# A change to a kernel

A Trainium2 kernel in Tile for eight cores. Each change is traced through the code before it is run; then its result is given, and at the end why.

## The inputs

From the reference program:

~~~python
kernel_name = 'mk_recurrent_d1_jaxref_r8_38261d'
~~~

The reference program's inputs, by name, type and shape, before any split over the cores:

~~~text
L0_attn_x: bfloat16 [16, 256, 128]
L0_attn_W_el: bfloat16 [128, 24]
L0_attn_b_el: bfloat16 [24]
L0_attn_W_le: bfloat16 [24, 128]
L0_attn_b_le: bfloat16 [128]
L0_ffn_router_w: bfloat16 [64, 128]
L0_ffn_e_bias: bfloat16 [64]
L0_ffn_Wg: bfloat16 [64, 128, 64]
L0_ffn_Wu: bfloat16 [64, 128, 64]
L0_ffn_Wd: bfloat16 [64, 64, 128]
L0_ffn_SWg: bfloat16 [128, 128]
L0_ffn_SWu: bfloat16 [128, 128]
L0_ffn_SWd: bfloat16 [128, 128]
~~~

## The kernel

This version passes the check below.

~~~python
import ml_dtypes
import numpy as np
import concourse.bass as bass
import concourse.tile as tile
from concourse import mybir
from concourse.libnrt import PhysicalAddress, get_dma_mask_from_physical, logical_to_physical_core_id
F32 = mybir.dt.float32
BF16 = mybir.dt.bfloat16
ACTF = mybir.ActivationFunctionType
ALU = mybir.AluOpType
AX = mybir.AxisListType
T = 512
NCH = 4
NH = 2
TH = T // NH
NB = 4
EB = 64 // NB
Q = 128 // EB
JJ = 64 // Q
_A = np.array([[1, 1, 1, 0, 1, 1, 1, 0, 0, 0, 1, 1], [1, 1, 0, 1, 1, 1, 0, 0, 0, 1, 1, 0], [1, 0, 1, 1, 1, 0, 0, 0, 1, 1, 0, 1], [0, 1, 1, 1, 0, 0, 0, 1, 1, 0, 1, 1], [0, 0, 0, 0, 1, 1, 1, 1, 1, 1, 1, 1], [1, 1, 1, 1, 0, 0, 0, 0, 0, 0, 0, 0], [0, 0, 0, 0, 1, 1, 1, 1, 0, 0, 0, 0], [1, 1, 0, 0, 1, 1, 0, 0, 1, 1, 0, 0], [1, 0, 1, 0, 1, 0, 1, 0, 1, 0, 1, 0], [0, 1, 0, 1, 0, 1, 0, 1, 0, 1, 0, 1], [1, 0, 0, 1, 1, 0, 0, 1, 1, 0, 0, 1], [0, 1, 1, 0, 0, 1, 1, 0, 0, 1, 1, 0]], dtype=np.float32)
def input_shard_spec():
    return {"L0_attn_x": (("core_a", "core_b", "hbm"), None, None)}
def _constants():
    n = np.arange(128)
    rows = []
    weight = []
    kk = []
    for k in range(65):
        rows.append(np.cos(2 * np.pi * k * n / 128))
        weight.append(0.0 if k == 0 else 1.0 if k == 64 else 2.0)
        kk.append(k / 128)
    for k in range(1, 64):
        rows.append(np.sin(2 * np.pi * k * n / 128))
        weight.append(2.0)
        kk.append(k / 128)
    basis = np.stack(rows)
    scaled = -basis * (np.array(weight) / 128)[:, None]
    ka = np.array(kk) + 1e-8
    c1 = np.stack([1 + 0.5 * ka, -1 - 0.1 * ka**2], 1)
    c2 = np.stack([ka - np.pi, np.pi / 2 + ka], 1)
    sgn = np.tile(np.array([[0.2, -0.2]]), (128, 1))
    scs = np.array([2, 4, 8, 16, 32])
    lx = np.log(scs.astype(np.float64))
    den = 5 * np.sum(lx * lx) - np.sum(lx) ** 2
    ws = -(5 * lx - np.sum(lx)) / den
    k1 = np.arange(1024).reshape(128, 8) + 1
    dl = np.where(k1 > 1, np.log(k1) - np.log(np.maximum(k1 - 1, 1)), 0.0)
    wk = ws[None, :, None] * dl[:, None, :]
    parts = dict(
        kvals=k1,
        wk=wk.reshape(128, 40),
        c1=c1,
        c2=c2,
        sgn=sgn,
        basis=basis,
        scaled=scaled,
    )
    off, o = {}, 0
    for k, v in parts.items():
        off[k] = (o, v.shape[1])
        o += v.shape[1]
    cm = np.concatenate(list(parts.values()), 1).astype(np.float32)
    ht = np.zeros((128, 12))
    ht[:24, :12] = np.concatenate([_A.T, np.eye(12)], axis=1).T
    rep = np.zeros((128, 64, Q))
    rep[np.arange(64), np.arange(64), :] = 1.0
    cb = np.concatenate([ht, rep.reshape(128, -1)], 1).astype(ml_dtypes.bfloat16)
    return cm, off, cb
class Kernel:
    def __init__(self, tc, ins, outs):
        self.tc, self.ins, self.out = tc, ins, outs[0]
        nc = self.nc = tc.nc
        self.V, self.S, self.G, self.PE = nc.vector, nc.scalar, nc.gpsimd, nc.tensor
    def run(self):
        tc = self.tc
        with (
            tc.tile_pool(name="const", bufs=1) as self.cp,
            tc.tile_pool(name="rot", bufs=6) as self.rp,
            tc.psum_pool(name="ps", bufs=1) as self.pp,
            tc.psum_pool(name="pgu", bufs=5) as self.pgu,
            tc.psum_pool(name="pa", bufs=1) as self.pa,
        ):
            every = self.every = self.cp.tile([128, NH, 8, TH], BF16, name="every")
            dall = self.dall = self.cp.tile([128, 8, 1], F32, name="dall")
            self.V.memset(every[:], 0.0)
            with tc.collective(replica_groups=[list(range(8))], shared_outs=[every[:], dall[:]], sems=NH + 1) as cc:
                self.cc = cc
                self.load()
                with tc.manual_schedule(engines={mybir.EngineType.PE, mybir.EngineType.DVE, mybir.EngineType.Activation, mybir.EngineType.Pool}):
                    self.norm()
                    self.experts()
                self.store()
    def sb(self, shape, dt, name):
        return self.cp.tile(shape, dt, name=name)
    def ps(self, shape, dt, name):
        return self.pp.tile(shape, dt, name=name, tag="ps")
    def gu(self, shape, dt, name):
        return self.pgu.tile(shape, dt, name=name, tag="gu")
    def K(self, name, p=128):
        o, w = self.co[name]
        return self.cst[:p, o : o + w]
    def load(self):
        nc, ins, G, S = self.nc, self.ins, self.G, self.S
        x = ins["L0_attn_x"]
        cm, self.co, cb = _constants()
        idn = nc.inline_tensor(np.eye(128).astype(ml_dtypes.bfloat16), "idn")
        cmain = nc.inline_tensor(cm, "cmain")
        cbf = nc.inline_tensor(cb, "cbf")
        sb = self.sb
        self.ident = sb([128, 128], BF16, "ident")
        self.x8 = sb([8, 128], BF16, "x8")
        self.rw = sb([64, 128], BF16, "rw")
        self.xs = sb([128, NCH, 128], BF16, "xs")
        self.cst = sb([128, cm.shape[1]], F32, "cst")
        self.bf = sb([128, cb.shape[1]], BF16, "bf")
        self.wel = sb([128, 24], F32, "wel")
        self.nbel = sb([128, 24], F32, "nbel")
        self.ebias = sb([128, 64], F32, "ebias")
        self.wle = sb([25, 128], BF16, "wle")
        self.wg = [sb([128, EB, 64], BF16, f"wg{b}") for b in range(NB)]
        self.wu = [sb([128, EB, 64], BF16, f"wu{b}") for b in range(NB)]
        self.wd = [sb([128, JJ, 128], BF16, f"wd{b}") for b in range(NB)]
        self.swg = sb([128, 128], BF16, "swg")
        self.swu = sb([128, 128], BF16, "swu")
        self.swd = sb([128, 128], BF16, "swd")
        def lw(q, b, k):
            es = slice(b * EB, (b + 1) * EB)
            if k == "d":
                q.dma_start(out=self.wd[b][:], in_=ins["L0_ffn_Wd"][es].rearrange("e (q j) h -> (e q) j h", q=Q))
            else:
                t, n = (self.wg, "L0_ffn_Wg") if k == "g" else (self.wu, "L0_ffn_Wu")
                q.dma_start(out=t[b][:], in_=ins[n][es].rearrange("e h i -> h e i"))
        q, a = nc.sync, nc.scalar
        xflat = x[:, :, :].rearrange("b s h -> (b s) h")
        q.dma_start(out=self.xs[:], in_=xflat.rearrange("(p c) h -> p c h", c=NCH))
        a.dma_start(out=self.ident[:], in_=idn[:, :])
        a.dma_start(out=self.rw[:], in_=ins["L0_ffn_router_w"][:, :])
        G.dma_start(out=self.x8[:], in_=x[0, 0:8, :])
        G.dma_start(out=self.ebias[:], in_=ins["L0_ffn_e_bias"][:].unsqueeze(0).to_broadcast([128, 64]))
        G.dma_start(out=self.wel[:], in_=ins["L0_attn_W_el"][:, :])
        G.dma_start(out=self.nbel[:], in_=ins["L0_attn_b_el"][:].unsqueeze(0).to_broadcast([128, 24]))
        lw(q, 0, "g")
        q.dma_start(out=self.swg[:], in_=ins["L0_ffn_SWg"][:, :])
        q.dma_start(out=self.swu[:], in_=ins["L0_ffn_SWu"][:, :])
        lw(q, 0, "u")
        q.dma_start(out=self.cst[:], in_=cmain[:, :])
        q.dma_start(out=self.bf[:], in_=cbf[:, :])
        q.dma_start(out=self.swd[:], in_=ins["L0_ffn_SWd"][:, :])
        lw(q, 0, "d")
        for k in "gud":
            lw(q, 1, k)
        q.dma_start(out=self.wle[0:24, :], in_=ins["L0_attn_W_le"][:, :])
        q.dma_start(out=self.wle[24:25, :], in_=ins["L0_attn_b_le"][:].unsqueeze(0))
        for b in (2, 3):
            for k in "gud":
                lw(q, b, k)
    def split3(self, E, src, out, tmp):
        E.tensor_copy(out[0], src)
        E.tensor_tensor(tmp, src, out[0], ALU.subtract)
        E.tensor_copy(out[1], tmp)
        E.tensor_tensor(out[2], tmp, out[1], ALU.subtract)
    def norm(self):
        V, S, G, PE, sb, ps = self.V, self.S, self.G, self.PE, self.sb, self.gu
        xs, ident = self.xs, self.ident
        bits = self.bits = sb([128, NCH, 25], BF16, "bits")
        G.memset(bits[:], 1.0)
        ones = sb([128, 128], BF16, "ones16")
        V.memset(ones[:], 1.0)
        self.onesf = sb([128, 128], F32, "onesf")
        G.memset(self.onesf[:], 1.0)
        st = sb([128, NCH, 6], F32, "st")
        mv = sb([128, NCH, 2], F32, "mv")
        rs = self.rs = sb([128, NCH], F32, "rs")
        st8 = sb([8, 6], F32, "st8")
        mv8 = sb([8, 2], F32, "mv8")
        rs8 = sb([8, 2], F32, "rs8")
        V.memset(rs8[:], -0.5)
        acc8 = sb([8, 5], F32, "acc8")
        cnt8 = sb([8, 5], F32, "cnt8")
        V.memset(acc8[:], 0.0)
        V.memset(cnt8[:], 0.0)
        ebh = self.ebh = sb([128, 64], F32, "ebh")
        G.tensor_scalar(ebh[:], self.ebias[:], 0.5, None, ALU.add)
        G.tensor_scalar(self.nbel[:], self.nbel[:], -1.0, None, ALU.mult)
        S.preload_act_table(ACTF.Sqrt)
        pxt = ps([128, NCH, 128], BF16, "pxt")
        xt = self.xt = sb([128, NCH, 128], BF16, "xt")
        for c in range(NCH):
            PE.transpose(pxt[:, c, :], xs[:, c, :], ident[:])
        for c in range(NCH):
            V.bn_stats(st[:, c, :], xs[:, c, :])
        for c in range(NCH):
            V.bn_aggr(mv[:, c, :], st[:, c, :])
        prw = ps([128, 64], BF16, "prw")
        PE.transpose(prw[:], self.rw[:], ident[0:64, 0:64])
        rwt = sb([128, 64], BF16, "rwt")
        S.copy(rwt[:], prw[:])
        S.copy(xt[:], pxt[:])
        pws = ps([128, 64], F32, "pws")
        PE.matmul(pws[:], lhsT=ones[:], rhs=rwt[:], start=True, stop=True)
        nws = sb([128, 64], F32, "nws")
        V.tensor_scalar(rs[:], mv[:, :, 1], 1e-5, None, ALU.add)
        S.activation(rs[:], rs[:], ACTF.Sqrt)
        S.preload_act_table(ACTF.Silu)
        V.bn_stats(st8[:], self.x8[:])
        V.tensor_scalar(nws[:], pws[:], -1.0, None, ALU.mult)
        V.bn_aggr(mv8[:], st8[:])
        G.tensor_scalar(mv8[:, 1:2], mv8[:, 1:2], 1e-5, None, ALU.add)
        G.tensor_tensor(rs8[:, 0:1], mv8[:, 1:2], rs8[:, 1:2], ALU.pow)
        plg = ps([128, NCH, 64], F32, "plg")
        for c in range(NCH):
            PE.matmul(plg[:, c, :], lhsT=xt[:, c, :], rhs=rwt[:], start=True, stop=True)
        lg = sb([128, NCH, 64], F32, "lg")
        def logit(c):
            V.scalar_tensor_tensor(lg[:, c, :], nws[:], mv[:, c, 0:1], plg[:, c, :], ALU.mult, ALU.add)
        logit(0)
        V.reciprocal(rs[:], rs[:])
        logit(1)
        xn = sb([128, NCH, 128], BF16, "xn")
        pxb = ps([128, T], BF16, "pxb")
        rsh = sb([128, NCH], F32, "rsh")
        th = self.th = sb([128, NCH, 64], F32, "th")
        V.tensor_scalar(rsh[:], rs[:], 0.5, None, ALU.mult)
        for c in range(NCH):
            if c > 1:
                logit(c)
            S.activation(th[:, c, :], lg[:, c, :], ACTF.Tanh, scale=rsh[:, c : c + 1])
            V.tensor_scalar(xn[:, c, :], xs[:, c, :], mv[:, c, 0:1], rs[:, c : c + 1], ALU.subtract, ALU.mult)
            PE.transpose(pxb[:, c * 128 : (c + 1) * 128], xn[:, c, :], ident[:])
        sc = self.sc = sb([128, NCH, 64], F32, "sc")
        S.activation(sc[:], th[:], ACTF.Copy, scale=0.5, bias=0.5)
        xb = self.xb = sb([128, T], BF16, "xb")
        V.tensor_copy(xb[:], pxb[:])
        xn8 = self.xn8 = sb([8, 128], F32, "xn8")
        V.tensor_scalar(xn8[:], self.x8[:], mv8[:, 0:1], rs8[:, 0:1], ALU.subtract, ALU.mult)
        self.acc8, self.cnt8 = acc8, cnt8
        self.box = [(1, 4), (1, 16), (1, 64), (2, 128), (8, 128)]
        self.junk = [sb([8, 128], F32, f"junk{k}") for k in range(5)]
    def route(self, fill):
        V, S, G, PE, sb, ps = self.V, self.S, self.G, self.PE, self.sb, self.gu
        th = self.th
        sc = self.sc
        sfc = sb([128, NCH, 8, 8], F32, "sfc")
        V.scalar_tensor_tensor(sfc[:].rearrange("p c g k -> p c (g k)"), th[:], 0.5, self.ebh[:].unsqueeze(1).to_broadcast([128, NCH, 64]), ALU.mult, ALU.add)
        fill()
        a = sfc[:].rearrange("p c g k -> p (c g) k")
        NG = NCH * 8
        h1 = sb([128, NG, 4], F32, "h1")
        l1 = sb([128, NG, 4], F32, "l1")
        V.tensor_tensor(h1[:], a[:, :, 0:4], a[:, :, 4:8], ALU.max)
        V.tensor_tensor(l1[:], a[:, :, 0:4], a[:, :, 4:8], ALU.min)
        fill()
        h2 = sb([128, NG, 2], F32, "h2")
        m2 = sb([128, NG, 2], F32, "m2")
        l2 = sb([128, NG, 2], F32, "l2")
        V.tensor_tensor(h2[:], h1[:, :, 0:2], h1[:, :, 2:4], ALU.max)
        V.tensor_tensor(m2[:], h1[:, :, 0:2], h1[:, :, 2:4], ALU.min)
        V.tensor_tensor(l2[:], l1[:, :, 0:2], l1[:, :, 2:4], ALU.max)
        fill()
        V.tensor_tensor(l2[:], l2[:], m2[:], ALU.max)
        fill()
        h3 = sb([128, NG, 1], F32, "h3")
        m3 = sb([128, NG, 1], F32, "m3")
        l3 = sb([128, NG, 1], F32, "l3")
        V.tensor_tensor(h3[:], h2[:, :, 0:1], h2[:, :, 1:2], ALU.max)
        V.tensor_tensor(m3[:], h2[:, :, 0:1], h2[:, :, 1:2], ALU.min)
        V.tensor_tensor(l3[:], l2[:, :, 0:1], l2[:, :, 1:2], ALU.max)
        fill()
        V.tensor_tensor(l3[:], l3[:], m3[:], ALU.max)
        fill()
        gs = sb([128, NCH, 8], F32, "gs")
        V.tensor_tensor(gs[:].rearrange("p c (g o) -> p (c g) o", o=1), h3[:], l3[:], ALU.add)
        fill()
        g8 = sb([128, NCH, 8], F32, "g8")
        for c in range(NCH):
            V.max(g8[:, c, :], gs[:, c, :])
        fill()
        V.memset(g8[:, :, 4:8], 3e38)
        fill()
        gr = sb([128, NCH, 8], F32, "gr")
        for c in range(NCH):
            V.match_replace(gr[:, c, :], g8[:, c, :], gs[:, c, :], -1e30)
        fill()
        mk = sb([128, NCH, 64], F32, "mk")
        V.scalar_tensor_tensor(
            mk[:].rearrange("p c (g k) -> p (c g) k", k=8),
            gr[:].rearrange("p c (g o) -> p (c g) o", o=1).to_broadcast([128, NG, 8]),
            -1e30, a, ALU.is_equal, ALU.mult,
        )
        fill()
        e8 = sb([128, NCH, 8], F32, "e8")
        rp = sb([128, NCH, 64], F32, "rp")
        ws = sb([128, NCH, 64], F32, "ws")
        sm = sb([128, NCH], F32, "sm")
        cf = sb([128, NCH, 64], BF16, "cf")
        for c in range(NCH):
            V.max(e8[:, c, :], mk[:, c, :])
        for c in range(NCH):
            V.match_replace(rp[:, c, :], e8[:, c, :], mk[:, c, :], -1e30)
        for c in range(NCH):
            V.scalar_tensor_tensor(ws[:, c, :], rp[:, c, :], -1e30, sc[:, c, :], ALU.is_equal, ALU.mult, accum_out=sm[:, c : c + 1])
        fill()
        V.tensor_scalar(sm[:], sm[:], 1e-20, 0.4, ALU.add, ALU.mult)
        fill()
        V.reciprocal(sm[:], sm[:])
        fill()
        V.tensor_tensor(cf[:], ws[:], sm[:].unsqueeze(2).to_broadcast([128, NCH, 64]), ALU.mult)
        self.cf = cf
        c64 = sb([64, T], BF16, "c64")
        yield
        pct = self.pctile
        V.tensor_copy(c64[:], pct[:])
        yield
        self.ct = []
        for b in range(NB):
            pcr = ps([128, T], F32, "pcr")
            PE.matmul(pcr[:], lhsT=self.bf[0:64, 12 + b * 128 : 140 + b * 128], rhs=c64[:], start=True, stop=True)
            t = sb([128, T], BF16, f"ct{b}")
            if b == 0:
                V.tensor_copy(t[:], pcr[:])
            else:
                S.copy(t[:], pcr[:])
            self.ct.append(t)
            yield
    def pct(self):
        pct = self.pctile = self.gu([64, T], BF16, "pct")
        for c in range(NCH):
            self.PE.transpose(pct[:, c * 128 : (c + 1) * 128], self.cf[:, c, :], self.ident[:])
    def prefix(self):
        V, PE, sb, ps = self.V, self.PE, self.sb, self.ps
        for s, (n, w) in enumerate(self.box):
            V.scalar_tensor_tensor(
                self.junk[s][0:n, 0:w], self.xn8[0:n, 0:w], 4.0 ** -(s + 1), self.onesf[0:n, 0:w], ALU.mult, ALU.mult,
                accum_out=self.acc8[0:n, s : s + 1],
            )
            yield
    def steps(self):
        V, S, G, PE, sb, ps, K = self.V, self.S, self.G, self.PE, self.sb, self.ps, self.K
        xn8, ident, bf, cc = self.xn8, self.ident, self.bf, self.cc
        pmean = ps([8, 5], F32, "pmean")
        PE.matmul(pmean[:], lhsT=self.onesf[0:8, 0:8], rhs=self.acc8[:], start=True, stop=True)
        yield 10
        mean8 = sb([8, 5], F32, "mean8")
        V.tensor_copy(mean8[:], pmean[:])
        for s, (n, w) in enumerate(self.box):
            V.scalar_tensor_tensor(
                self.junk[s][0:n, 0:w], xn8[0:n, 0:w], mean8[0:n, s : s + 1], self.onesf[0:n, 0:w], ALU.is_gt, ALU.mult,
                accum_out=self.cnt8[0:n, s : s + 1],
            )
            if s == 3:
                yield 11
        yield 12
        pcnt = ps([128, 5], F32, "pcnt")
        PE.matmul(pcnt[:], lhsT=self.onesf[0:8, :], rhs=self.cnt8[:], start=True, stop=True)
        yield 13
        cge = sb([128, 5, 8], F32, "cge")
        V.tensor_tensor(cge[:], pcnt[:].unsqueeze(2).to_broadcast([128, 5, 8]), K("kvals").unsqueeze(1).to_broadcast([128, 5, 8]), ALU.is_ge)
        dpart = sb([128, 1], F32, "dpart")
        junk2 = sb([128, 40], F32, "junk2")
        V.scalar_tensor_tensor(
            junk2[:], cge[:].rearrange("p s k -> p (s k)"), 1.0, K("wk"), ALU.mult, ALU.mult, accum_out=dpart[:],
        )
        yield 14
        pd = ps([128, 1], F32, "pd")
        PE.matmul(pd[:], lhsT=self.onesf[:], rhs=dpart[:], start=True, stop=True)
        yield 15
        Dm = sb([128, 1], F32, "Dm")
        V.tensor_scalar(Dm[:], pd[:], 1.0, 2.0, ALU.max, ALU.min)
        inc = cc.remote_dma_broadcast_einops(self.dall[:], Dm[:], remote_sem=cc.sems[NH], repeat="R p f -> S p R f")
        yield 18
        cc.wait_inc(cc.sems[NH], inc, acquire=[self.dall[:]])
        yield 19
        D = self.dall[:, 0, :]
        ar = sb([128, 2], F32, "ar")
        V.scalar_tensor_tensor(ar[:], K("sgn"), D, K("c1"), ALU.mult, ALU.add)
        V.scalar_tensor_tensor(ar[:], ar[:], D, K("c2"), ALU.mult, ALU.add)
        sn = sb([128, 2], F32, "sn")
        S.activation(sn[:], ar[:], ACTF.Sin)
        yield 20
        R = sb([128, 1], F32, "R")
        V.tensor_tensor(R[:], sn[:, 0:1], sn[:, 1:2], ALU.mult)
        br = sb([128, 128], F32, "br")
        V.tensor_scalar(br[:], K("scaled"), R[:], None, ALU.mult)
        yield 21
        pC = ps([128, 128], F32, "pC")
        PE.matmul(pC[:], lhsT=br[:], rhs=K("basis"), start=True, stop=True)
        yield 22
        Cf = sb([128, 128], F32, "Cf")
        Cb = sb([128, 128], BF16, "Cb")
        S.copy(Cf[:], pC[:])
        S.copy(Cb[:], pC[:])
        yield 23
        pM = ps([128, 24], F32, "pM")
        PE.matmul(pM[:], lhsT=Cf[:], rhs=self.wel[:], start=True, stop=True)
        yield 24
        M = sb([128, 24], F32, "M")
        M3 = sb([128, 3, 24], BF16, "M3")
        mt = sb([128, 24], F32, "mt")
        S.copy(M[:], pM[:])
        self.split3(G, M[:], [M3[:, k, :] for k in range(3)], mt[:])
        yield 25
        plat = ps([128, NCH, 24], F32, "plat")
        for c in range(NCH):
            for k in range(3):
                PE.matmul(plat[:, c, :], lhsT=self.xt[:, c, :], rhs=M3[:, k, :], start=k == 0, stop=k == 2)
        yield 26
        bits = self.bits
        for c in range(NCH):
            V.scalar_tensor_tensor(bits[:, c, 0:24], plat[:, c, :], self.rs[:, c : c + 1], self.nbel[:], ALU.mult, ALU.is_gt)
        yield 27
        pb = ps([24, T], BF16, "pb")
        for c in range(NCH):
            PE.transpose(pb[:, c * 128 : (c + 1) * 128], bits[:, c, 0:24], ident[:])
        bt = sb([24, T], BF16, "bt")
        S.copy(bt[:], pb[:])
        yield 28
        psyn = ps([128, NCH, 12], F32, "psyn")
        for c in range(NCH):
            PE.matmul(psyn[:, c, :], lhsT=bt[:, c * 128 : (c + 1) * 128], rhs=bf[0:24, 0:12], start=True, stop=True)
        yield 28
        syn = sb([128, NCH, 12], F32, "syn")
        V.tensor_scalar(syn[:], psyn[:], 0.5, None, ALU.is_gt)
        wt = sb([128, NCH], F32, "wt")
        V.tensor_reduce(wt[:], syn[:], AX.X, ALU.add)
        fix = sb([128, NCH, 12], BF16, "fix")
        V.scalar_tensor_tensor(fix[:], wt[:].unsqueeze(2).to_broadcast([128, NCH, 12]), 3.5, syn[:], ALU.is_lt, ALU.mult)
        V.tensor_tensor(bits[:, :, 0:12], bits[:, :, 0:12], fix[:], ALU.not_equal)
        yield 29
        pb2 = ps([25, T], BF16, "pb2")
        for c in range(NCH):
            PE.transpose(pb2[:, c * 128 : (c + 1) * 128], bits[:, c, :], ident[:])
        bt2 = sb([25, T], BF16, "bt2")
        S.copy(bt2[:], pb2[:])
        yield 30
        pss = ps([128, T], F32, "pss")
        PE.matmul(pss[:], lhsT=Cb[:], rhs=self.xb[:], start=True, stop=False)
        PE.matmul(pss[:], lhsT=self.wle[:], rhs=bt2[:], start=False, stop=True)
        sT = self.sT = sb([128, T], BF16, "sT")
        S.copy(sT[:], pss[:])
        yield 100
    def experts(self):
        V, S, G, PE, sb, rp = self.V, self.S, self.G, self.PE, self.sb, self.rp
        acc = [self.pa.tile([128, TH], F32, name=f"acc{h}", tag=f"acc{h}") for h in range(NH)]
        units = [("s", 0, None)]
        units += [(b, j, None) for b in (0, 1) for j in range(JJ)]
        units += [(b, j, hf) for hf in range(NH) for b in (2, 3) for j in range(0, JJ, 2)]
        n = len(units)
        nd = [0] * NH
        total = 1 + NB * JJ
        early = 8
        sT, uT, tT, hT = {}, {}, {}, {}
        def gate(i):
            b, j, hf = units[i]
            g = self.gu([128, 512], F32, "g")
            up = self.gu([128, 512], F32, "u")
            for w, sw, o in ((self.wg, self.swg, g), (self.wu, self.swu, up)):
                if b == "s":
                    PE.matmul(o[:], lhsT=sw[:], rhs=self.xb[:], start=True, stop=True)
                    continue
                v = w[b][:].rearrange("h e (q j) -> h (e q) j", j=JJ)
                if hf is None:
                    PE.matmul(o[:], lhsT=v[:, :, j], rhs=self.xb[:], start=True, stop=True)
                else:
                    for k in range(2):
                        PE.matmul(o[:, k * TH : (k + 1) * TH], lhsT=v[:, :, j + k], rhs=self.xb[:, hf * TH : (hf + 1) * TH], start=True, stop=True)
            s = rp.tile([128, 512], BF16, name="s", tag="s", bufs=10)
            S.activation(s[:], g[:], ACTF.Silu)
            if i < 11 or i % 2:
                uc = rp.tile([128, 512], BF16, name="uc", tag="uc", bufs=10)
                S.copy(uc[:], up[:])
                up = uc
            sT[i], uT[i] = s, up
        def prod(E, i):
            t = rp.tile([128, 512], BF16, name="t", tag="t", bufs=14)
            E.tensor_tensor(t[:], uT[i][:], sT[i][:], ALU.mult)
            tT[i] = t
        def coef(E, i):
            b, j, hf = units[i]
            t = tT[i]
            if b == "s":
                hT[i] = t
                return
            h = rp.tile([128, 512], BF16, name="h", tag="h", bufs=12)
            if hf is None:
                E.tensor_tensor(h[:], t[:], self.ct[b][:], ALU.mult)
            else:
                E.tensor_tensor(
                    h[:].rearrange("p (k t) -> p k t", k=2), t[:].rearrange("p (k t) -> p k t", k=2),
                    self.ct[b][:, hf * TH : (hf + 1) * TH].unsqueeze(1).to_broadcast([128, 2, TH]), ALU.mult,
                )
            hT[i] = h
        def down(i):
            b, j, hf = units[i]
            for k in range(2):
                a = k if hf is None else hf
                w = self.swd[:] if b == "s" else self.wd[b][:, j if hf is None else j + k, :]
                nd[a] += 1
                PE.matmul(acc[a][:], lhsT=w, rhs=hT[i][:, k * TH : (k + 1) * TH], start=nd[a] == 1, stop=nd[a] == total)
        pre = self.prefix()
        route = self.route(lambda: next(pre, None))
        def warm():
            PE.matmul(acc[0][:], lhsT=self.ident[:], rhs=self.xb[:, 0:TH], start=True, stop=True)
        for i in range(4):
            gate(i)
            prod(G, i)
            warm()
        next(route)
        for i in range(4, early):
            gate(i)
            if i < 6:
                prod(G, i)
            warm()
        self.pct()
        prod(V, 6)
        next(route)
        steps = self.steps()
        at = next(steps)
        pool_h = [i for i in range(1, 31) if i % 8 in (0, 2, 3, 5, 6)]
        dve_h = [i for i in range(1, n) if i not in pool_h]
        ndown = 0
        coef(V, 0)
        for i in range(early, n + 4):
            if i < n:
                gate(i)
            if i in (8, 9, 11, 13):
                next(route)
            if i == early:
                prod(V, 7)
            if early < i <= n:
                prod(V, i - 1)
            quota = 2
            while dve_h and dve_h[0] <= i - 2 and quota:
                coef(V, dve_h.pop(0))
                quota -= 1
            while pool_h and pool_h[0] <= i - 2 and (len(pool_h) and pool_h[0] <= i - 2):
                coef(G, pool_h.pop(0))
                if i < 20:
                    break
            quota = 0 if i < 10 else 2 if i - ndown > 8 else 1
            while quota and ndown < n - 2:
                down(ndown)
                ndown += 1
                quota -= 1
                if ndown == 25:
                    self.final(0, acc[0])
            while at <= i:
                at = next(steps)
        while ndown < n:
            down(ndown)
            ndown += 1
        self.final(1, acc[1])
    def final(self, hf, acc):
        V, S, PE, sb, ps, tc, cc = self.V, self.S, self.PE, self.sb, self.ps, self.tc, self.cc
        gT = sb([128, TH], BF16, f"gT{hf}")
        S.activation(gT[:], acc[:], ACTF.Silu)
        nch = NCH // NH
        cs = slice(hf * nch, (hf + 1) * nch)
        fT = sb([128, TH], BF16, f"fT{hf}")
        V.tensor_tensor(fT[:], gT[:], self.sT[:, hf * TH : (hf + 1) * TH], ALU.mult)
        pf = ps([128, nch, 128], BF16, "pf")
        for c in range(nch):
            PE.transpose(pf[:, c, :], fT[:, c * 128 : (c + 1) * 128], self.ident[:])
        res = sb([128, nch, 128], BF16, f"res{hf}")
        V.tensor_tensor(res[:], pf[:], self.xs[:, cs, :], ALU.add)
        ov = self.ov = self.out[:, :, :].rearrange("b s h -> (b s) h").rearrange("(r p f c) h -> p r f (c h)", r=8, p=128, f=NH)
        self.nc.sync.dma_start(out=ov[:, 0, hf, :], in_=res[:].rearrange("p c h -> p (c h)"))
        for arm in tc.SwitchCoreId([mybir.EngineType.Pool]):
            base = arm.logical - arm.logical % 8
            rank = arm.logical % 8
            me = arm.pa
            dst = PhysicalAddress.from_phys(logical_to_physical_core_id(base, arm.node_id_4), node_id=arm.node_id_4)
            if rank == 0:
                if hf == 0:
                    cc.wait_entry_barrier(synchronizes=[self.every[:, hf]])
                    continue
                n = 0
                for r in range(1, 8):
                    src = logical_to_physical_core_id(base + r, arm.node_id_4)
                    n += bin(get_dma_mask_from_physical(src, dst.phys)).count("1")
                for f in range(NH):
                    cc.wait_inc(cc.sems[f], n, acquire=[self.every[:, f]])
            else:
                cc.remote_dma(
                    self.every[:, hf, rank, :], res[:].rearrange("p c h -> p (c h)"), remote_sem=cc.sems[hf],
                    pid=dst.pnc, routing_id=dst.rid,
                    dma_engine_mask=get_dma_mask_from_physical(me.phys, dst.phys),
                )
    def store(self):
        for hf in range(NH):
            q = (self.nc.sync, self.nc.scalar)[hf]
            q.dma_start(out=self.ov[:, 1:8, hf, :], in_=self.every[:, hf, 1:8, :])
def kernel(tc, ins, outs):
    Kernel(tc, ins, outs).run()
~~~

## The check

Each version is built for the chip and then run in the instruction-level simulator with its race detector on. The run must end, and the outputs must be finite and agree with the reference within bounds. A version can fail by a data race, a semaphore race, a deadlock, NaN or inf, wrong values, a read of memory that it has not written, or a refusal by the build. The simulator fills memory that was never written with NaN and refuses most reads of bytes that still belong to an earlier tile. Tile gives a tile its slot at its first write; tiles of one tag take their slots in the order in which the code first writes them, while other ready work may be reordered; a deadlock over slots is found when the kernel is built. The race detector takes semaphore waits and drains, with what follows from them, as order. Queue order serves between TensorE's matmuls and transposes, except in the row-tile case below; on another engine it does not order a compute instruction's write after an earlier compute instruction's read, whatever the distance. It also counts as data races, when nothing orders them, two engines on one PSUM bank and 32-partition quadrant, reads included; two matmuls from different row tiles of one tiling mode into one bank and quadrant; and two Pool instructions in which different Q7 cores both read or both write the same 16 partitions, the cores being counted from each operand's start partition. A wait on an engine's compute instruction covers its earlier compute instructions. Most reads of SBUF or PSUM bytes last written under another tensor's name are refused, padding included.

## Change 1, to the kernel above

~~~diff
--- before.py
+++ after.py
@@ -11,8 +11,8 @@
 AX = mybir.AxisListType
 T = 512
 NCH = 4
-NH = 2
-TH = T // NH
+PARTS = [(0, 384), (384, 512)]
+NH = len(PARTS)
 NB = 4
 EB = 64 // NB
 Q = 128 // EB
@@ -80,16 +80,15 @@
             tc.psum_pool(name="pgu", bufs=5) as self.pgu,
             tc.psum_pool(name="pa", bufs=1) as self.pa,
         ):
-            every = self.every = self.cp.tile([128, NH, 8, TH], BF16, name="every")
+            every = self.every = self.cp.tile([128, 8, T], BF16, name="every")
             dall = self.dall = self.cp.tile([128, 8, 1], F32, name="dall")
-            self.V.memset(every[:], 0.0)
+            self.V.memset(every[:, 1:8, :], 0.0)
             with tc.collective(replica_groups=[list(range(8))], shared_outs=[every[:], dall[:]], sems=NH + 1) as cc:
                 self.cc = cc
                 self.load()
-                with tc.manual_schedule(engines={mybir.EngineType.PE, mybir.EngineType.DVE, mybir.EngineType.Activation, mybir.EngineType.Pool}):
+                with tc.manual_schedule(engines={mybir.EngineType.PE, mybir.EngineType.DVE, mybir.EngineType.Activation, mybir.EngineType.Pool, mybir.EngineType.SP}):
                     self.norm()
                     self.experts()
-                self.store()
     def sb(self, shape, dt, name):
         return self.cp.tile(shape, dt, name=name)
     def ps(self, shape, dt, name):
@@ -134,7 +133,7 @@
         xflat = x[:, :, :].rearrange("b s h -> (b s) h")
         q.dma_start(out=self.xs[:], in_=xflat.rearrange("(p c) h -> p c h", c=NCH))
         a.dma_start(out=self.ident[:], in_=idn[:, :])
-        a.dma_start(out=self.rw[:], in_=ins["L0_ffn_router_w"][:, :])
+        q.dma_start(out=self.rw[:], in_=ins["L0_ffn_router_w"][:, :])
         G.dma_start(out=self.x8[:], in_=x[0, 0:8, :])
         G.dma_start(out=self.ebias[:], in_=ins["L0_ffn_e_bias"][:].unsqueeze(0).to_broadcast([128, 64]))
         G.dma_start(out=self.wel[:], in_=ins["L0_attn_W_el"][:, :])
@@ -194,8 +193,8 @@
         prw = ps([128, 64], BF16, "prw")
         PE.transpose(prw[:], self.rw[:], ident[0:64, 0:64])
         rwt = sb([128, 64], BF16, "rwt")
+        S.copy(xt[:], pxt[:])
         S.copy(rwt[:], prw[:])
-        S.copy(xt[:], pxt[:])
         pws = ps([128, 64], F32, "pws")
         PE.matmul(pws[:], lhsT=ones[:], rhs=rwt[:], start=True, stop=True)
         nws = sb([128, 64], F32, "nws")
@@ -312,16 +311,14 @@
         V.tensor_copy(c64[:], pct[:])
         yield
         self.ct = []
+        pcr = ps([128, T], F32, "pcr")
+        PE.matmul(pcr[:], lhsT=self.bf[0:EB, 12 : 140], rhs=c64[0:EB, :], start=True, stop=True)
         for b in range(NB):
-            pcr = ps([128, T], F32, "pcr")
-            PE.matmul(pcr[:], lhsT=self.bf[0:64, 12 + b * 128 : 140 + b * 128], rhs=c64[:], start=True, stop=True)
-            t = sb([128, T], BF16, f"ct{b}")
-            if b == 0:
-                V.tensor_copy(t[:], pcr[:])
-            else:
-                S.copy(t[:], pcr[:])
-            self.ct.append(t)
-            yield
+            self.ct.append(sb([128, T], BF16, f"ct{b}"))
+        V.tensor_copy(self.ct[0][:], pcr[:])
+        for b in range(1, NB):
+            self.nc.sync.dma_start(out=self.ct[b][:], in_=c64[b * EB : (b + 1) * EB, :].unsqueeze(1).to_broadcast([EB, Q, T]))
+        yield
     def pct(self):
         pct = self.pctile = self.gu([64, T], BF16, "pct")
         for c in range(NCH):
@@ -440,66 +437,69 @@
         yield 100
     def experts(self):
         V, S, G, PE, sb, rp = self.V, self.S, self.G, self.PE, self.sb, self.rp
-        acc = [self.pa.tile([128, TH], F32, name=f"acc{h}", tag=f"acc{h}") for h in range(NH)]
-        units = [("s", 0, None)]
-        units += [(b, j, None) for b in (0, 1) for j in range(JJ)]
-        units += [(b, j, hf) for hf in range(NH) for b in (2, 3) for j in range(0, JJ, 2)]
+        acc = [self.pa.tile([128, hi - lo], F32, name=f"acc{lo}", tag=f"acc{lo}") for lo, hi in PARTS]
+        units = [("s", [0], 0, T)]
+        units += [(b, [j], 0, T) for b in (0, 1, 2) for j in range(JJ)]
+        last_a = len(units) + JJ - 1
+        for lo, hi in PARTS:
+            k = 512 // (hi - lo)
+            units += [(3, list(range(j, j + k)), lo, hi) for j in range(0, JJ, k)]
         n = len(units)
-        nd = [0] * NH
+        nd = [0] * len(PARTS)
         total = 1 + NB * JJ
         early = 8
         sT, uT, tT, hT = {}, {}, {}, {}
         def gate(i):
-            b, j, hf = units[i]
-            g = self.gu([128, 512], F32, "g")
-            up = self.gu([128, 512], F32, "u")
-            for w, sw, o in ((self.wg, self.swg, g), (self.wu, self.swu, up)):
-                if b == "s":
-                    PE.matmul(o[:], lhsT=sw[:], rhs=self.xb[:], start=True, stop=True)
-                    continue
-                v = w[b][:].rearrange("h e (q j) -> h (e q) j", j=JJ)
-                if hf is None:
-                    PE.matmul(o[:], lhsT=v[:, :, j], rhs=self.xb[:], start=True, stop=True)
-                else:
-                    for k in range(2):
-                        PE.matmul(o[:, k * TH : (k + 1) * TH], lhsT=v[:, :, j + k], rhs=self.xb[:, hf * TH : (hf + 1) * TH], start=True, stop=True)
-            s = rp.tile([128, 512], BF16, name="s", tag="s", bufs=10)
+            b, js, lo, hi = units[i]
+            w, m = hi - lo, len(js)
+            g = self.gu([128, m * w], F32, "g")
+            up = self.gu([128, m * w], F32, "u")
+            for wt, sw, o in ((self.wg, self.swg, g), (self.wu, self.swu, up)):
+                for k, j in enumerate(js):
+                    lhs = sw[:] if b == "s" else wt[b][:].rearrange("h e (q j) -> h (e q) j", j=JJ)[:, :, j]
+                    PE.matmul(o[:, k * w : (k + 1) * w], lhsT=lhs, rhs=self.xb[:, lo:hi], start=True, stop=True)
+            s = rp.tile([128, m * w], BF16, name="s", tag="s", bufs=10)
             S.activation(s[:], g[:], ACTF.Silu)
             if i < 11 or i % 2:
-                uc = rp.tile([128, 512], BF16, name="uc", tag="uc", bufs=10)
+                uc = rp.tile([128, m * w], BF16, name="uc", tag="uc", bufs=10)
                 S.copy(uc[:], up[:])
                 up = uc
             sT[i], uT[i] = s, up
         def prod(E, i):
-            t = rp.tile([128, 512], BF16, name="t", tag="t", bufs=14)
+            t = rp.tile(list(sT[i].shape), BF16, name="t", tag="t", bufs=14)
             E.tensor_tensor(t[:], uT[i][:], sT[i][:], ALU.mult)
             tT[i] = t
         def coef(E, i):
-            b, j, hf = units[i]
+            b, js, lo, hi = units[i]
+            w, m = hi - lo, len(js)
             t = tT[i]
             if b == "s":
                 hT[i] = t
                 return
-            h = rp.tile([128, 512], BF16, name="h", tag="h", bufs=12)
-            if hf is None:
-                E.tensor_tensor(h[:], t[:], self.ct[b][:], ALU.mult)
+            h = rp.tile([128, m * w], BF16, name="h", tag="h", bufs=12)
+            if m == 1:
+                E.tensor_tensor(h[:], t[:], self.ct[b][:, lo:hi], ALU.mult)
             else:
                 E.tensor_tensor(
-                    h[:].rearrange("p (k t) -> p k t", k=2), t[:].rearrange("p (k t) -> p k t", k=2),
-                    self.ct[b][:, hf * TH : (hf + 1) * TH].unsqueeze(1).to_broadcast([128, 2, TH]), ALU.mult,
+                    h[:].rearrange("p (k t) -> p k t", k=m), t[:].rearrange("p (k t) -> p k t", k=m),
+                    self.ct[b][:, lo:hi].unsqueeze(1).to_broadcast([128, m, w]), ALU.mult,
                 )
             hT[i] = h
         def down(i):
-            b, j, hf = units[i]
-            for k in range(2):
-                a = k if hf is None else hf
-                w = self.swd[:] if b == "s" else self.wd[b][:, j if hf is None else j + k, :]
-                nd[a] += 1
-                PE.matmul(acc[a][:], lhsT=w, rhs=hT[i][:, k * TH : (k + 1) * TH], start=nd[a] == 1, stop=nd[a] == total)
+            b, js, lo, hi = units[i]
+            w = hi - lo
+            for k, j in enumerate(js):
+                lhs = self.swd[:] if b == "s" else self.wd[b][:, j, :]
+                for a, (pl, ph) in enumerate(PARTS):
+                    l, r = max(lo, pl), min(hi, ph)
+                    if l >= r:
+                        continue
+                    nd[a] += 1
+                    PE.matmul(acc[a][:], lhsT=lhs, rhs=hT[i][:, k * w + l - lo : k * w + r - lo], start=nd[a] == 1, stop=nd[a] == total)
         pre = self.prefix()
         route = self.route(lambda: next(pre, None))
         def warm():
-            PE.matmul(acc[0][:], lhsT=self.ident[:], rhs=self.xb[:, 0:TH], start=True, stop=True)
+            PE.matmul(acc[0][:, 0:256], lhsT=self.ident[:], rhs=self.xb[:, 0:256], start=True, stop=True)
         for i in range(4):
             gate(i)
             prod(G, i)
@@ -515,14 +515,14 @@
         next(route)
         steps = self.steps()
         at = next(steps)
-        pool_h = [i for i in range(1, 31) if i % 8 in (0, 2, 3, 5, 6)]
+        pool_h = [i for i in range(1, n - 3) if i % 8 in (0, 2, 3, 5, 6)]
         dve_h = [i for i in range(1, n) if i not in pool_h]
         ndown = 0
         coef(V, 0)
-        for i in range(early, n + 4):
+        for i in range(early, n + 6):
             if i < n:
                 gate(i)
-            if i in (8, 9, 11, 13):
+            if i == 8:
                 next(route)
             if i == early:
                 prod(V, 7)
@@ -532,62 +532,73 @@
             while dve_h and dve_h[0] <= i - 2 and quota:
                 coef(V, dve_h.pop(0))
                 quota -= 1
-            while pool_h and pool_h[0] <= i - 2 and (len(pool_h) and pool_h[0] <= i - 2):
+            while pool_h and pool_h[0] <= i - 2:
                 coef(G, pool_h.pop(0))
                 if i < 20:
                     break
+            while at <= i:
+                at = next(steps)
             quota = 0 if i < 10 else 2 if i - ndown > 8 else 1
-            while quota and ndown < n - 2:
+            while quota and ndown < n - 1 and ndown in hT:
                 down(ndown)
                 ndown += 1
                 quota -= 1
-                if ndown == 25:
-                    self.final(0, acc[0])
-            while at <= i:
-                at = next(steps)
+                if ndown == last_a + 1:
+                    fin = self.final(0, acc[0])
+                    next(fin)
+                elif ndown == last_a + 2:
+                    next(fin)
         while ndown < n:
             down(ndown)
             ndown += 1
-        self.final(1, acc[1])
-    def final(self, hf, acc):
-        V, S, PE, sb, ps, tc, cc = self.V, self.S, self.PE, self.sb, self.ps, self.tc, self.cc
-        gT = sb([128, TH], BF16, f"gT{hf}")
+        fin = self.final(1, acc[1])
+        next(fin)
+        next(fin)
+    def final(self, a, acc):
+        V, S, PE, sb, ps, tc, cc, q = self.V, self.S, self.PE, self.sb, self.ps, self.tc, self.cc, self.nc.sync
+        lo, hi = PARTS[a]
+        nch = (hi - lo) // 128
+        cs = slice(lo // 128, hi // 128)
+        gT = sb([128, hi - lo], BF16, f"gT{a}")
         S.activation(gT[:], acc[:], ACTF.Silu)
-        nch = NCH // NH
-        cs = slice(hf * nch, (hf + 1) * nch)
-        fT = sb([128, TH], BF16, f"fT{hf}")
-        V.tensor_tensor(fT[:], gT[:], self.sT[:, hf * TH : (hf + 1) * TH], ALU.mult)
+        fT = sb([128, hi - lo], BF16, f"fT{a}")
+        V.tensor_tensor(fT[:], gT[:], self.sT[:, lo:hi], ALU.mult)
+        yield
         pf = ps([128, nch, 128], BF16, "pf")
         for c in range(nch):
             PE.transpose(pf[:, c, :], fT[:, c * 128 : (c + 1) * 128], self.ident[:])
-        res = sb([128, nch, 128], BF16, f"res{hf}")
+        res = sb([128, nch, 128], BF16, f"res{a}")
         V.tensor_tensor(res[:], pf[:], self.xs[:, cs, :], ALU.add)
-        ov = self.ov = self.out[:, :, :].rearrange("b s h -> (b s) h").rearrange("(r p f c) h -> p r f (c h)", r=8, p=128, f=NH)
-        self.nc.sync.dma_start(out=ov[:, 0, hf, :], in_=res[:].rearrange("p c h -> p (c h)"))
+        resf = res[:].rearrange("p c h -> p (c h)")
+        ov = self.ov = self.out[:, :, :].rearrange("b s h -> (b s) h").rearrange("(r p c) h -> p r (c h)", r=8, p=128)
+        if a == 0:
+            q.dma_start(out=ov[:, 0, lo:hi], in_=resf)
         for arm in tc.SwitchCoreId([mybir.EngineType.Pool]):
             base = arm.logical - arm.logical % 8
             rank = arm.logical % 8
             me = arm.pa
             dst = PhysicalAddress.from_phys(logical_to_physical_core_id(base, arm.node_id_4), node_id=arm.node_id_4)
             if rank == 0:
-                if hf == 0:
-                    cc.wait_entry_barrier(synchronizes=[self.every[:, hf]])
+                if a == 0:
+                    cc.wait_entry_barrier(synchronizes=[self.every[:, :, lo:hi]])
                     continue
                 n = 0
                 for r in range(1, 8):
                     src = logical_to_physical_core_id(base + r, arm.node_id_4)
                     n += bin(get_dma_mask_from_physical(src, dst.phys)).count("1")
-                for f in range(NH):
-                    cc.wait_inc(cc.sems[f], n, acquire=[self.every[:, f]])
+                for f, (l, h) in enumerate(PARTS):
+                    cc.wait_inc(cc.sems[f], n, acquire=[self.every[:, :, l:h]])
             else:
                 cc.remote_dma(
-                    self.every[:, hf, rank, :], res[:].rearrange("p c h -> p (c h)"), remote_sem=cc.sems[hf],
+                    self.every[:, rank, lo:hi], resf, remote_sem=cc.sems[a],
                     pid=dst.pnc, routing_id=dst.rid,
                     dma_engine_mask=get_dma_mask_from_physical(me.phys, dst.phys),
                 )
-    def store(self):
-        for hf in range(NH):
-            q = (self.nc.sync, self.nc.scalar)[hf]
-            q.dma_start(out=self.ov[:, 1:8, hf, :], in_=self.every[:, hf, 1:8, :])
+        if a:
+            l, h = PARTS[0]
+            q.dma_start(out=ov[:, 1:8, l:h], in_=self.every[:, 1:8, l:h])
+            q.dma_start(out=ov[:, 0, lo:hi], in_=resf)
+            self.nc.scalar.dma_start(out=ov[:, 1:8, lo:hi], in_=self.every[:, 1:8, lo:hi])
+        yield
 def kernel(tc, ins, outs):
     Kernel(tc, ins, outs).run()
~~~

### Trace

1. The diff, in order.
   - `PARTS = [(0, 384), (384, 512)]` replaces `TH`; `NH` stays 2.
   - `every` becomes `[128, 8, T]`; the memset covers rows 1:8. SP joins the manual schedule; the trailing `self.store()` goes.
   - The `rw` load moves to the sync queue; the `xt` and `rwt` copies swap.
   - `route`: one `pcr` matmul for `ct0`; `ct1..3` come by DMA from `c64`.
   - `experts`: new unit list, widths and accumulators; changed `pool_h`, loop bound `n + 6`, down loop and steps position.
   - `final` becomes a generator with two yields; the stores move into it.

2. Constants. `NB = 4`, so `EB = 16`, `Q = 8`, `JJ = 8`. The units are 1 shared, then 3 × 8 = 24, which makes 25, so `last_a = 25 + 8 - 1 = 32`. Part 0 has `k = 512 // 384 = 1`, 8 units (25 to 32). Part 1 has `k = 4`, 2 units (33, 34). So `n = 35`.

3. Do the accumulation groups close? `total = 33`. Part 0 gets 1 + 24 + 8 = 33 matmuls and part 1 gets 1 + 24 + 2 × 4 = 33. The `start` and `stop` flags fall on the first and last. acc0 is 1536 bytes and acc1 512 bytes, one bank each; with 5 for `pgu` and 1 for `ps` the eight banks are used exactly. `warm` writes acc0 columns 0:256 before the first `down`, whose `start` overwrites all 384. The four `start=True` matmuls of units 33 and 34 share a bank, but on disjoint columns and each alone in its group. The Trainium skill's PSUM page says that a first matmul clears bits, not data, so nothing is lost.

4. Is the replication the same? The old `ct[b]` row `e*8+q` is `c64[b*16+e]`. The new matmul uses rows 0:16 of the selector and columns 12:140, which hold the ones for e below 16; the dropped rows were zero in those columns. The DMA source runs over 16 partitions, 8 repeats at step 0 and 512 elements, landing on partitions `e*8+q`. Its partition comes from dim 0 alone, and a source may repeat. `c64` is written by `V.tensor_copy(c64[:], pct[:])` before that resume, and Tile tracks the dependency. The route generator needs three resumes: one after unit 3, one after `prod(V, 6)`, one at `i == 8`. All three occur.

5. Output indexing. `"(r p c) h -> p r (c h)"` with r=8, p=128 gives c=4 and 512 columns. Columns 0:384 are c = 0..2, matching `cs = slice(0, 3)` and the token order `c * 128 + p` of `xb`. Row 0 of `every` is not memset; is it read? The stores read `every[:, 1:8, ...]` only. That closes it.

6. Does `sT` exist when `final` first needs it? The steps position is `while at <= i: at = next(steps)`. The position 30 resumes at i=30, which sets `self.sT`. It now runs before the down loop of the same trip, so any final at or after i=30 has it.

7. When do the two halves of `final(0)` run? The lines are `if ndown == last_a + 1:` (33) with a `next(fin)`, and `elif ndown == last_a + 2:` (34) with the second. The quota is `0 if i < 10 else 2 if i - ndown > 8 else 1`, taken once per trip.
   - i=10: 10 - 0 = 10, quota 2, `ndown` = 2.
   - i=11: 11 - 2 = 9, quota 2, `ndown` = 4.
   - i=12: 12 - 4 = 8, quota 1, `ndown` = 5.
   - i=13: 13 - 5 = 8, quota 1, `ndown` = 6.
   - i=30: 30 - 22 = 8, quota 1, `ndown` = 23.
   
   So after each trip from i=12, `ndown = i - 7`.

8. The last trip. `range(early, n + 6)` is `range(8, 41)`, so it ends at i=40. There `ndown` goes from 32 to 33 and the quota is spent. That meets `last_a + 1`: `fin = self.final(0, acc[0])` and one `next`, which issues `gT0` and `fT0` and stops at the first yield. Could an earlier stall on `ndown in hT` let the count run further? A quota of 2 is granted only when the lag exceeds 8, which leaves a lag of at least 7, so 33 is the maximum at i=40. The value 34 is not reached within the loop.

9. What follows the loop. `while ndown < n:` issues `down(33)` and `down(34)` and holds no `next(fin)`. Then `fin = self.final(1, acc[1])` rebinds the name, and both following `next(fin)` calls act on part 1. The generator of part 0 is dropped at its first yield.

10. What the lost half held for a=0: `pf`, `res0`, the store `ov[:, 0, 0:384]`, rank 0's `cc.wait_entry_barrier`, and for ranks 1 to 7 `cc.remote_dma(self.every[:, rank, lo:hi], resf, remote_sem=cc.sems[a]`. No other line increments `cc.sems[0]`: part 1 raises `cc.sems[1]`, and the broadcast raises `cc.sems[NH]`, that is 2.

11. The wait that remains. In `final(1)`, rank 0 runs `for f, (l, h) in enumerate(PARTS): cc.wait_inc(cc.sems[f], n, ...)`. For f=0 it asks for `n`, the sum of the mask bits of seven peers, on a semaphore that stays at 0. The Pool queue of rank 0 stops there, and the store of `every[:, 1:8, 0:384]`, which depends on the acquire, never goes. The other cores would finish with `ov[:, 0, 0:384]` unwritten, but rank 0 never ends.

12. Remaining places. The `xt`/`rwt` copy swap keeps both writers ahead of their readers. `pool_h` runs to 31 and is emptied before the tail; units 32 to 34 go to V, so `hT[33]` and `hT[34]` exist for the drain loop.

13. Weighing. The missing half is fixed when the Python runs, on every schedule. The missing output columns are a fault too, but comparing them requires the run to end, and rank 0 waits on a semaphore that nothing raises. A builder check on the unbalanced collective is possible, but no printed line shows one. The forecast is a hang.

Verdict before the run: it deadlocks (chance of passing: 4 in 100).

### Result

The version deadlocked.

~~~text
concourse.bass_interp.DeadlockException: Deadlock detected!
 Core 0 deadlocked waiting for Sem101 (collective_0_88), sem=0 is_ge 80 in instruction I-4721
 Core 0 deadlocked waiting for Sem96 (barrier_Pool_Activation_PE_DVE_SP_gather), sem=3 is_ge 4 in instruction I-3775
~~~

## Trying a fix

Steps 8 to 10 find it: at i=40 `ndown` is only 33, so `res0` is never sent. Core 0's `Sem101`, evidently `cc.sems[0]`, stays 0 of 80. Since `cc.wait_inc` holds no queue, the likely waiter is the sync-queue store; the barrier at 3 of 4 likely follows.

~~~diff
--- before.py
+++ after.py
@@ -520,5 +520,5 @@
         ndown = 0
         coef(V, 0)
-        for i in range(early, n + 6):
+        for i in range(early, n + 7):
             if i < n:
                 gate(i)
~~~

At i=41 the lag is 8, so one quota issues `down(33)`, `ndown` becomes 34 and the second `next(fin)` runs once, before `down(34)`. Every peer then raises `cc.sems[0]`. All gates, products, coefficients and steps are already out by then. New risks are code that never ran: `pf` in the single `ps` slot after `pss`, 768 bytes for `res0`, and part 0's sends and barrier. Part 1 has the same form, so a hidden fault or wrong values are less likely than a pass. Chance of passing: 86 in 100.

The patched version passed the check.

The pass confirms that part 0's second half was the missing piece: one more trip makes `ndown` 34 and resumes `fin` before `down(34)`. Semaphore counts and values agree in the simulator; the patched version was not run on a chip. The patch cures the fault and gives up nothing of the change. It still relies on the loop bound matching the quota.

## Why change 1 failed

The rule comes from the code: a count announced on a semaphore needs a line that raises it, and a generator does nothing past a `yield` until it is resumed. Before the change `final` was a plain function, so the call at `ndown == 25`, which the main loop reached well before its last trip, issued the sends and the entry barrier whole. A chip would hang as well: the sends are absent from the program, and the Trainium skill's page on hangs names unsatisfiable waits as a cause.

The trace in hindsight. Steps 8 and 9 decided it: 33 at i = 40, then a tail without `next(fin)`. The cause is the real one.

Step 11 is false in "The Pool queue of rank 0 stops there": a plain `wait_inc` executes nothing, and the wait falls on what uses the acquired `every`, first the store on `q`. Its next clause, that this store never goes, holds.

Step 12 is false in "`pool_h` runs to 31": `range(1, n - 3)` ends at 31, but 31 % 8 is 7, so its last member is 30. Nothing hangs on it.

The result settles step 13's doubt about a builder check: the program was built and ran. The missing columns of step 10 were not compared in the failing run; the patched version issues that store again, and its outputs passed.

To carry over. When a function becomes a generator resumed at exact counter values, run the counter to the loop's last trip and check that the loop or its tail makes every remaining resume, above all where the later half holds the sends for an announced semaphore count.
